# A change to a kernel

A Trainium2 kernel in Tile for eight cores. Each change is traced through the code before it is run; then its result is given, and at the end why.

## The inputs

From the reference program:

~~~python
kernel_name = 'mk_conv_seq_d2_conv_nhwc256_c2f12c'
~~~

The reference program's inputs, by name, type and shape, before any split over the cores:

~~~text
x: bfloat16 [4, 64, 64, 256]
L0_conv_Wf: bfloat16 [256, 32]
L0_conv_bf: bfloat16 [32]
L0_conv_Wg: bfloat16 [256, 32]
L0_conv_bg: bfloat16 [32]
L0_conv_Wh: bfloat16 [256, 128]
L0_conv_bh: bfloat16 [128]
L0_conv_Wo: bfloat16 [128, 256]
L0_conv_bo: bfloat16 [256]
L1_conv_Wq: bfloat16 [256, 256]
L1_conv_Wk: bfloat16 [256, 256]
L1_conv_Wv1: bfloat16 [256, 256]
L1_conv_Wv2: bfloat16 [256, 256]
L1_conv_Wo: bfloat16 [256, 256]
L1_conv_ln_agg_g: bfloat16 [256]
L1_conv_ln_agg_b: bfloat16 [256]
L1_conv_W1: bfloat16 [256, 512]
L1_conv_b1: bfloat16 [512]
L1_conv_W2: bfloat16 [512, 256]
L1_conv_b2: bfloat16 [256]
L1_conv_ln_out_g: bfloat16 [256]
L1_conv_ln_out_b: bfloat16 [256]
~~~

## The kernel

This version passes the check below.

~~~python
import numpy as np
from concourse import bass, mybir
from concourse.libnrt import PhysicalAddress, get_dma_mask_from_physical, logical_to_physical_core_id
from concourse.kernels.custom_comms.operand import DstId, remote_transfer
BF = mybir.dt.bfloat16
F32 = mybir.dt.float32
ALU = mybir.AluOpType
ACTF = mybir.ActivationFunctionType
POOL = mybir.EngineType.Pool
SP = mybir.EngineType.SP
PEE = mybir.EngineType.PE
ACTE = mybir.EngineType.Activation
DVEE = mybir.EngineType.DVE
def input_shard_spec():
    return {"x": (("core_a", "core_b"), None, None, None)}
def _xfer(dst_phys, mask, sem, src, dst):
    pa = PhysicalAddress.from_phys(dst_phys)
    return remote_transfer(
        dst_ids=[DstId(rid=pa.rid, pnc=pa.pnc)], dma_engine_mask=mask, remote_sem=sem.sem, src=src, dst=dst
    )
def _exchange(tc, cc, sem, pairs):
    per = 16 // len(pairs)
    for arm in tc.SwitchCoreId([POOL], n=128):
        me = arm.pa.phys
        free = get_dma_mask_from_physical(me, me ^ 1)
        eng = [e for e in range(16) if free >> e & 1]
        ts = []
        for k, (src, dst) in enumerate(pairs):
            mask = sum(1 << e for e in eng[k * per:(k + 1) * per])
            ts.append(_xfer(me ^ 1, mask, sem, src, dst))
        cc.remote_dma_fused(ts)
    return per * len(pairs)
def _gather_out(tc, cc, sem, src, dst_of_rank, store, acquire):
    for arm in tc.SwitchCoreId([POOL, SP], n=512):
        me = arm.pa.phys
        r = arm.logical % 8
        if r == 0:
            cc.wait_inc(sem, 7 * 8, acquire=acquire)
            store()
            continue
        root = logical_to_physical_core_id(arm.logical - r, arm.node_id_4, trn_type="TRN2")
        free = get_dma_mask_from_physical(me, root)
        eng = [e for e in range(16) if free >> e & 1][:8]
        cc.remote_dma_fused([_xfer(root, sum(1 << e for e in eng), sem, src, dst_of_rank(r))])
RLO, RHI = 2.0 ** -100, 2.0 ** 80
def kernel(tc, ins, outs):
    nc = tc.nc
    out = outs[0]
    hs = [nc.sync.partition_id() % 2, nc.scalar.partition_id() % 2]
    identd = nc.inline_tensor(np.eye(128, dtype=np.float32), name="identd")
    with tc.sbuf_pool(name="flag", bufs=1) as fp:
        flag = fp.tile([128, 8, 16], BF, name="flag")
        bad = fp.tile([128, 1], F32, name="bad")
        _layers(tc, ins, out, hs, identd, flag, bad)
        redo = nc.values_load(bad[0:1, 0:1].bitcast(mybir.dt.int32))
        with tc.If(redo != 0):
            _layers(tc, ins, out, hs, identd, None, None)
def _layers(tc, ins, out, hs, identd, flag, bad):
    nc = tc.nc
    V, S, G, T = nc.vector, nc.scalar, nc.gpsimd, nc.tensor
    safe = flag is None
    NP = 8
    stage = [nc.dram_tensor(f"stage{t}{'s' if safe else ''}", [256, 2, 4, 256], BF) for t in range(NP)]
    from contextlib import ExitStack
    st = ExitStack()
    wp = st.enter_context(tc.sbuf_pool(name="w", bufs=1))
    bigp = st.enter_context(tc.sbuf_pool(name="big", bufs=1))
    sc = ExitStack()
    scp = sc.enter_context(tc.sbuf_pool(name="sc", bufs=1))
    l0 = ExitStack()
    lp = l0.enter_context(tc.sbuf_pool(name="l0", bufs=1, side="right"))
    pp = l0.enter_context(tc.sbuf_pool(name="pp", bufs=4, side="right"))
    xlp = l0.enter_context(tc.sbuf_pool(name="xl", bufs=1, side="right"))
    x = ins["x"]
    xsb = [xlp.tile([128, 16, 256], BF, name=f"xsb{rh}") for rh in range(2)]
    def load_x(rh, t0, t1):
        for ch in range(2):
            eng, h = ((nc.sync, hs[0]), (nc.scalar, hs[1]))[ch]
            o = (h * 32, 32 - h * 32)
            src = x[0, bass.ds(o[rh], 32), bass.ds(o[ch], 32), :].rearrange("(t r) c d -> r c t d", r=2)
            for r in range(2):
                p0 = r * 64 + ch * 32
                eng.dma_start(out=xsb[rh][p0:p0 + 32, t0:t1, :], in_=src[r][:, t0:t1, :])
    load_x(0, 0, 16)
    load_x(1, 0, 16)
    def load(name, shape, src, dt=BF, eng=None):
        early = name in ("identf", "wf1", "wg1", "bfr", "bgr", "wh", "wo0", "bh", "bo", "wq", "wk", "wv1", "wo1", "w2")
        t = (scp if early else wp).tile(shape, dt, name=name)
        (eng or nc.gpsimd).dma_start(out=t[:], in_=src)
        return t
    def w3(k):
        return ins[k][:, :].rearrange("(a p) d -> p a d", p=128)
    def col(k):
        return ins[k][:].rearrange("(a p) -> p a", p=128)
    def row(k):
        return ins[k][:].rearrange("(o d) -> o d", o=1)
    identf = load("identf", [128, 128], identd[:, :], dt=F32)
    wf1 = load("wf1", [128, 2, 32], w3("L0_conv_Wf"))
    wg1 = load("wg1", [128, 2, 32], w3("L0_conv_Wg"))
    bfr = load("bfr", [1, 32], row("L0_conv_bf"))
    bgr = load("bgr", [1, 32], row("L0_conv_bg"))
    wh = load("wh", [128, 2, 128], w3("L0_conv_Wh"))
    wo0 = load("wo0", [128, 256], ins["L0_conv_Wo"][:, :])
    bh = load("bh", [128, 1], ins["L0_conv_bh"][:].rearrange("(d o) -> d o", o=1))
    bo = load("bo", [128, 2], col("L0_conv_bo"))
    wq = load("wq", [128, 2, 256], w3("L1_conv_Wq"))
    wk = load("wk", [128, 2, 256], w3("L1_conv_Wk"))
    wv1 = load("wv1", [128, 2, 256], w3("L1_conv_Wv1"))
    wv2 = load("wv2", [128, 2, 256], w3("L1_conv_Wv2"))
    wo1 = load("wo1", [128, 2, 256], w3("L1_conv_Wo"))
    w1 = load("w1", [128, 2, 512], w3("L1_conv_W1"))
    w2 = load("w2", [128, 4, 256], w3("L1_conv_W2"))
    b1 = load("b1", [128, 4], col("L1_conv_b1"))
    g1 = load("g1", [128, 2], col("L1_conv_ln_agg_g"))
    bb1 = load("bb1", [128, 2], col("L1_conv_ln_agg_b"))
    b2c = load("b2c", [128, 2], col("L1_conv_b2"))
    g2b = load("g2b", [128, 256], row("L1_conv_ln_out_g").to_broadcast([128, 256]))
    b2b = load("b2b", [128, 256], row("L1_conv_ln_out_b").to_broadcast([128, 256]))
    ms = ExitStack()
    ms.enter_context(tc.manual_schedule(engines={PEE, ACTE, DVEE, POOL}))
    ident = wp.tile([128, 128], BF, name="ident")
    V.tensor_copy(ident[:], identf[:])
    wf = scp.tile([128, 2, 4, 32], BF, name="wf")
    wg = scp.tile([128, 2, 4, 32], BF, name="wg")
    V.tensor_copy(wf[:], wf1[:].unsqueeze(2).to_broadcast([128, 2, 4, 32]))
    V.tensor_copy(wg[:], wg1[:].unsqueeze(2).to_broadcast([128, 2, 4, 32]))
    bff = wp.tile([128, 1], F32, name="bff")
    bgf = wp.tile([128, 1], F32, name="bgf")
    bgq = wp.tile([128, 1], F32, name="bgq")
    ones_row = wp.tile([1, 128], BF, name="ones_row")
    V.memset(ones_row[:], 1.0)
    epst = wp.tile([128, 1], F32, name="epst")
    G.memset(epst[:], 1e-5)
    b1f = wp.tile([128, 4], F32, name="b1f")
    bop = wp.tile([128, 2], F32, name="bop")
    idc = wp.tile([128, 2, 256], BF, name="idc")
    wo1c = wp.tile([128, 2, 256], BF, name="wo1c")
    w2c = wp.tile([128, 4, 256], BF, name="w2c")
    def setup_idc():
        V.memset(idc[:], -1.0 / 256.0)
        for a in range(2):
            V.tensor_scalar_add(out=idc[:, a, a * 128:(a + 1) * 128], in0=identf[:], scalar1=-1.0 / 256.0)
    def setup_g():
        V.tensor_copy(g1f[:], g1[:])
        V.tensor_add(out=hb[:], in0=bb1[:], in1=b2c[:])
    def centre(src, dst, n, sm):
        def f1():
            V.reduce_sum(out=sm[:], in_=src[:], axis=mybir.AxisListType.X)
            V.tensor_scalar_mul(out=sm[:], in0=sm[:], scalar1=1.0 / 256.0)
        def f2():
            for k in range(n):
                V.tensor_scalar_sub(out=dst[:, k, :], in0=src[:, k, :], scalar1=sm[:, k:k + 1])
        return [f1, f2]
    g1f = wp.tile([128, 2], F32, name="g1f")
    hb = wp.tile([128, 2], F32, name="hb")
    sm2 = wp.tile([128, 2], F32, name="sm2")
    sm4 = wp.tile([128, 4], F32, name="sm4")
    setup_parts = [setup_idc, setup_g] + centre(wo1, wo1c, 2, sm2) + centre(w2, w2c, 4, sm4)
    Xo = [scp.tile([128, 2, 8, 64], BF, name=f"Xo{q}") for q in range(4)]
    Xt = [scp.tile([128, 2, 8, 64], BF, name=f"Xt{q}") for q in range(4)]
    Xc = bigp.tile([128, 2, 32, 2, 64], BF, name="Xc")
    Xco = bigp.tile([128, 2, 32, 2, 32], BF, name="Xco")
    qT = scp.tile([128, 2, 32, 64], BF, name="qT")
    kT = scp.tile([128, 2, 64, 64], BF, name="kT")
    Bt = bigp.tile([128, 32, 256], BF, name="Bt")
    cc = st.enter_context(
        tc.collective(
            replica_groups=[list(range(8))],
            shared_outs=[t[:] for t in Xt] + [r[:, :, :, :] for r in stage] + ([] if safe else [flag[:]]),
            sems=4 + NP + 1,
        )
    )
    xT = lp.tile([128, 2, 4096], BF, name="xT")
    Fr = lp.tile([128, 4096], BF, name="Fr")
    Gr = lp.tile([128, 2048], BF, name="Gr")
    Vt = lp.tile([128, 32, 130], BF, name="Vt")
    V.memset(Vt[:, :, 128:130], 1.0)
    QB = scp.tile([128, 2, 64, 4, 32], BF, name="QB")
    G.memset(QB[:], 0.0)
    def late_bias():
        ptmp = xtile()
        for a in range(2):
            T.matmul(ptmp[:, a:a + 1], lhsT=wo0[:, a * 128:(a + 1) * 128], rhs=bh[:], start=True, stop=True)
        V.tensor_add(out=bop[:], in0=ptmp[:, 0:2], in1=bo[:])
        ptmp2 = xtile()
        for f in range(4):
            for a in range(2):
                T.matmul(ptmp2[:, f:f + 1], lhsT=w1[:, a, f * 128:(f + 1) * 128], rhs=b2c[:, a:a + 1], start=a == 0, stop=a == 1)
        V.tensor_sub(out=b1f[:], in0=b1[:], in1=ptmp2[:, 0:4])
    def unit(u):
        c0 = u * 512
        def tr():
            pt = xtile(BF, 1024)
            for a in range(2):
                for k in range(4):
                    t = u * 4 + k
                    T.transpose(pt[:, a * 512 + k * 128:a * 512 + (k + 1) * 128], xsb[t // 16][:, t % 16, a * 128:(a + 1) * 128], ident[:])
            pv = pt[:].rearrange("p (a c) -> p a c", a=2)
            if u < 2:
                V.tensor_copy(xT[:, 0, c0:c0 + 512], pv[:, 0])
                S.copy(xT[:, 1, c0:c0 + 512], pv[:, 1])
            else:
                V.tensor_copy(xT[:, :, c0:c0 + 512], pv)
        def fg(w, dst):
            def f():
                pf = xtile()
                for a in range(2):
                    T.matmul(pf[:], lhsT=w[:, a].rearrange("p r d -> p (r d)"), rhs=xT[:, a, c0:c0 + 512], start=a == 0, stop=a == 1)
                if u < 2 and dst is Gr:
                    S.activation(dst[:, c0:c0 + 512], pf[:], ACTF.Identity, bias=bgq[:], scale=0.25)
                elif dst is Fr:
                    V.tensor_scalar_add(out=dst[:, c0:c0 + 512], in0=pf[:], scalar1=bff[:])
                else:
                    V.tensor_scalar(out=dst[:, c0:c0 + 512], in0=pf[:], scalar1=bgf[:], scalar2=0.25, op0=ALU.add, op1=ALU.mult)
            return f
        def v():
            pv = xtile()
            for k in range(4):
                d = c0 + k * 128
                for a in range(2):
                    T.matmul(pv[:, k * 128:(k + 1) * 128], lhsT=xT[:, a, d:d + 128], rhs=wh[:, a, :], start=a == 0, stop=a == 1)
            (S.copy if u < 2 else V.tensor_copy)(Vt[:, u * 4:u * 4 + 4, 0:128], pv[:].rearrange("p (k v) -> p k v", k=4))
        gs = [fg(wg, Gr)] if u < 4 else []
        return [tr, fg(wf, Fr)] + gs + [v]
    psX = l0.enter_context(tc.psum_pool(name="psX", bufs=2))
    psS = l0.enter_context(tc.psum_pool(name="psS", bufs=2))
    psO = l0.enter_context(tc.psum_pool(name="psO", bufs=1))
    def xtile(dt=F32, n=512):
        return psX.tile([128, n], dt, name="xb")
    def proj_qk(w, dst, q, g):
        def f():
            pq = xtile()
            for a in range(2):
                T.matmul(pq[:], lhsT=w[:, a, g * 128:(g + 1) * 128], rhs=Xo[q][:, a].rearrange("p r c -> p (r c)"), start=a == 0, stop=a == 1)
            V.tensor_copy(dst[:, g, q * 8:q * 8 + 8, :].rearrange("p r c -> p (r c)"), pq[:])
        return f
    def spread_q(q, g):
        def f():
            for hh in range(4):
                sl = slice(32 * hh, 32 * hh + 32)
                cp = G.tensor_copy
                if q == 3:
                    cp = (S.copy, S.copy, V.tensor_copy, G.tensor_copy)[hh]
                cp(QB[sl, g, :, hh, q * 8:q * 8 + 8], qT[sl, g, q * 8:q * 8 + 8, :].rearrange("p i l -> p l i"))
        return f
    def proj_b(q, m):
        def f():
            pb = xtile()
            for j in range(2):
                for a in range(2):
                    r = m * 4 + j * 2
                    T.matmul(pb[:, j * 256:(j + 1) * 256], lhsT=Xo[q][:, a, r:r + 2, :].rearrange("p r c -> p (r c)"), rhs=wv1[:, a, :], start=a == 0, stop=a == 1)
            r0 = q * 8 + m * 4
            for k in range(2):
                for rep in range(2):
                    (S.copy if q == 3 else V.tensor_copy)(Bt[64 * rep:64 * rep + 64, r0 + k:r0 + k + 3:2, :], pb[64 * k:64 * k + 64, :].rearrange("p (j d) -> p j d", j=2))
        return f
    def proj_k_other(q, g):
        def f():
            pk = xtile()
            r0 = 32 + q * 8
            for a in range(2):
                T.matmul(pk[:], lhsT=wk[:, a, g * 128:(g + 1) * 128], rhs=Xc[:, a, :, :, r0:r0 + 8].rearrange("p j s r -> p r s j"), start=a == 0, stop=a == 1)
            V.tensor_copy(kT[:, g, r0:r0 + 8, :].rearrange("p r c -> p (r c)"), pk[:])
        return f
    def relayout_other(qt):
        for s in range(2):
            for a in range(2):
                V.tensor_copy(Xc[:, a, :, s, 32 + qt * 8:32 + qt * 8 + 8].rearrange("p j r -> p r j"), Xt[qt][:, a, :, (1 - s) * 32:(1 - s) * 32 + 32])
    def relayout_own(dst, q, a, eng):
        eng(dst[:, a, :, :, q * 8:q * 8 + 8].rearrange("p j s r -> p r s j"), Xo[q][:, a].rearrange("p r (s j) -> p r s j", s=2))
    groups = []
    for qt in range(4):
        k = 0
        while k < 32:
            nk = 2
            groups.append((qt, list(range(k, k + nk))))
            k += nk
    stiles = {}
    def emit_S(n):
        qt, gk = groups[n]
        s = psS.tile([128, 2, 512], F32, name="s")
        for i, kt in enumerate(gk):
            T.matmul(s[:, i, :], lhsT=Fr[:, kt * 128:(kt + 1) * 128], rhs=Gr[:, qt * 512:(qt + 1) * 512], start=True, stop=not safe)
            if safe:
                T.matmul(s[:, i, :], lhsT=ones_row[:], rhs=mrow[:, qt * 512:(qt + 1) * 512], start=False, stop=True)
        stiles[n] = s
    ons, onTs = {}, {}
    def normalise_q(qt, o):
        rD = lp.tile([128, 2, 2, 1], F32, name="rD", bufs=2)
        o4 = o[:, :, 0:258].rearrange("p b (c v) -> p b c v", c=2)
        V.reciprocal(rD[:], o4[:, :, :, 128:129])
        if not safe:
            V.tensor_copy(rall[:, qt * 4:qt * 4 + 4], rD[:].rearrange("p b c o -> p (b c o)"))
        on = lp.tile([128, 2, 2, 128], BF, name="on", bufs=2)
        V.tensor_mul(out=on[:], in0=o4[:, :, :, 0:128], in1=rD[:].to_broadcast([128, 2, 2, 128]))
        ons[qt] = on
    def finish_q(qt):
        q0 = qt * 512
        def f1():
            pt = xtile(BF, 512)
            for c in range(4):
                T.transpose(pt[:, c * 128:(c + 1) * 128], ons[qt][:, c // 2, c % 2, :], ident[:])
            onT = lp.tile([128, 512], BF, name="onT", bufs=2)
            V.tensor_copy(onT[:], pt[:])
            onTs[qt] = onT
        def f2(a):
            def f():
                y = xtile()
                T.matmul(y[:], lhsT=wo0[:, a * 128:(a + 1) * 128], rhs=onTs[qt][:], start=True, stop=True)
                V.scalar_tensor_tensor(out=Xo[qt][:, a].rearrange("p r c -> p (r c)"), in0=y[:], scalar=bop[:, a:a + 1], in1=xT[:, a, q0:q0 + 512], op0=ALU.add, op1=ALU.add)
            return f
        def f3():
            n = _exchange(tc, cc, cc.sems[qt], [(Xo[qt][:], Xt[qt][:])])
            cc.wait_inc(cc.sems[qt], n, acquire=[Xt[qt][:]])
            for a in range(2):
                if qt == 3:
                    relayout_own(Xc, qt, a, S.copy)
                else:
                    relayout_own(Xc, qt, a, G.tensor_copy)
                    relayout_own(Xco, qt, a, G.tensor_copy)
        chain = [[f1], [f2(0)], [f2(1), f3]]
        chain += [[proj_qk(wq, qT, qt, g)] for g in range(2)]
        chain += [[proj_qk(wk, kT, qt, g)] for g in range(2)]
        for g in range(2):
            chain[3 + g].append(spread_q(qt, g))
        bs = [proj_b(qt, m) for m in range(2)]
        return chain, bs
    def other_q(qt):
        return [[lambda: relayout_other(qt)]] + [[proj_k_other(qt, g)] for g in range(2)]
    rall = None if safe else bigp.tile([128, 16], F32, name="rall")
    sched = {}
    mrow = lp.tile([1, 2048], BF, name="mrow") if safe else None
    def row_max():
        for c in range(16):
            mx = lp.tile([128, 8], F32, name="mx", bufs=2)
            for k in range(4):
                s = psS.tile([128, 2, 512], F32, name="s")
                for i in range(2):
                    kb = k * 2 + i
                    T.matmul(s[:, i, :], lhsT=Gr[:, c * 128:(c + 1) * 128], rhs=Fr[:, kb * 512:(kb + 1) * 512], start=True, stop=True)
                V.reduce_max(out=mx[:, k * 2:k * 2 + 2], in_=s[:], axis=mybir.AxisListType.X)
            m1 = lp.tile([128, 1], F32, name="m1", bufs=2)
            V.reduce_max(out=m1[:], in_=mx[:], axis=mybir.AxisListType.X)
            mb = lp.tile([128, 1], BF, name="mb", bufs=2)
            V.tensor_scalar_mul(out=mb[:], in0=m1[:], scalar1=-1.0)
            pm = xtile()
            T.matmul(pm[0:1, 0:128], lhsT=mb[:], rhs=ident[:], start=True, stop=True)
            V.tensor_copy(mrow[:, c * 128:(c + 1) * 128], pm[0:1, 0:128])
    def at(n, fs):
        sched.setdefault(n, []).extend(fs)
    for u in range(2, 0 if safe else 8):
        us = unit(u)
        n0 = (u - 2) * 2
        at(n0, us[:1])
        at(n0 + 1, us[1:])
    at(13, [late_bias])
    for k, f in enumerate(setup_parts):
        at((28, 29, 44, 45, 46, 47)[k], [f])
    for qt in range(3):
        chain, bs = finish_q(qt)
        n0 = 16 * (qt + 1)
        for k, c in enumerate(chain):
            at(n0 + 1 + k, c)
        for k, b in enumerate(bs):
            at(n0 + 9 + k, [b])
        if qt > 0:
            oth = other_q(qt - 1)
            at(n0 + 6, oth[0])
            for k, c in enumerate(oth[1:]):
                at(n0 + 11 + k, c)
    def early_bias():
        pb = xtile()
        for k, r in enumerate((bfr, bgr)):
            rr = scp.tile([1, 4, 32], BF, name=f"brr{k}")
            V.tensor_copy(rr[:], r[:].unsqueeze(1).to_broadcast([1, 4, 32]))
            T.matmul(pb[:, k:k + 1], lhsT=rr[:].rearrange("p a b -> p (a b)"), rhs=ones_row[:, 0:1], start=True, stop=True)
        V.tensor_copy(bff[:], pb[:, 0:1])
        V.tensor_copy(bgf[:], pb[:, 1:2])
        V.tensor_scalar_mul(out=bgq[:], in0=bgf[:], scalar1=0.25)
    u0, u1 = unit(0), unit(1)
    u0[0]()
    early_bias()
    u0[1]()
    u0[2]()
    if safe:
        for f in [u0[3]] + u1 + [f for u in range(2, 8) for f in unit(u)]:
            f()
        row_max()
        emit_S(0)
        emit_S(1)
    else:
        emit_S(0)
        emit_S(1)
        for f in (u1[0], u0[3], u1[1], u1[2]):
            f()
        sched[0].insert(0, u1[3])
    for n, (qt, gk) in enumerate(groups):
        p = pp.tile([128, 2, 512], BF, name="p")
        S.activation(p[:], stiles.pop(n)[:], ACTF.Exp)
        if n + 2 < len(groups):
            emit_S(n + 2)
        if gk[0] == 0:
            o = psO.tile([128, 2, 512], F32, name="o")
        for i, kt in enumerate(gk):
            for c in range(4):
                T.matmul(o[:, c // 2, (c % 2) * 129:(c % 2) * 129 + 129], lhsT=p[:, i, c * 128:(c + 1) * 128], rhs=Vt[:, kt, 0:129], start=kt == 0 and c % 2 == 0, stop=kt == 31 and c % 2 == 1)
        if gk[-1] == 31:
            normalise_q(qt, o)
        for f in sched.get(n, []):
            f()
    chain, last_b = finish_q(3)
    oth = other_q(2)
    oth[0][0]()
    order = [chain[0], oth[1], chain[1], oth[2], chain[2], chain[3], chain[4], chain[5], chain[6]]
    for c in order:
        for f in c:
            f()
    l0.close()
    mp = st.enter_context(tc.sbuf_pool(name="l1", bufs=1, side="right"))
    yp = st.enter_context(tc.sbuf_pool(name="y", bufs=4, side="right"))
    ps2 = st.enter_context(tc.psum_pool(name="ps2", bufs=2))
    ps1 = st.enter_context(tc.psum_pool(name="ps1", bufs=2))
    psH = st.enter_context(tc.psum_pool(name="psH", bufs=1))
    Ct = mp.tile([128, 32, 256], BF, name="Ct")
    E = mp.tile([128, 2, 2, 64, 32], BF, name="E")
    EBs = [mp.tile([128, 2, 2, 2, 128], BF, name=f"EB{k}") for k in range(3)]
    for eb in EBs:
        G.memset(eb[:], 0.0)
    def one(dt=F32, n=512):
        return ps1.tile([128, n], dt, name="one")
    def proj_b_last(m):
        pb = one()
        for j in range(2):
            for a in range(2):
                r = m * 4 + j * 2
                T.matmul(pb[:, j * 256:(j + 1) * 256], lhsT=Xo[3][:, a, r:r + 2, :].rearrange("p r c -> p (r c)"), rhs=wv1[:, a, :], start=a == 0, stop=a == 1)
        for k in range(2):
            for rep in range(2):
                S.copy(Bt[64 * rep:64 * rep + 64, 24 + m * 4 + k:24 + m * 4 + k + 3:2, :], pb[64 * k:64 * k + 64, :].rearrange("p (j d) -> p j d", j=2))
    def proj_k_last(g):
        pk = one()
        for a in range(2):
            T.matmul(pk[:], lhsT=wk[:, a, g * 128:(g + 1) * 128], rhs=Xc[:, a, :, :, 56:64].rearrange("p j s r -> p r s j"), start=a == 0, stop=a == 1)
        S.copy(kT[:, g, 56:64, :].rearrange("p r c -> p (r c)"), pk[:])
    def proj_c(m, eng):
        pc = one()
        for k in range(2):
            j2 = m * 2 + k
            for a in range(2):
                T.matmul(pc[:, k * 256:(k + 1) * 256], lhsT=Xc[:, a, j2].rearrange("p s l -> p (s l)"), rhs=wv2[:, a, :], start=a == 0, stop=a == 1)
        dst = Ct[:, m * 2:m * 2 + 2, :].rearrange("p i d -> p (i d)")
        if eng == 0:
            V.tensor_copy(dst, pc[:])
        else:
            S.copy(dst, pc[:])
    lmax = yp.tile([128, 2048], F32, name="Y")[:, 0:512].rearrange("p (g b j) -> p g b j", g=2, b=4) if safe else None
    sub = None
    def scores(g, lb):
        s = ps2.tile([128, 16, 2, 32], F32, name="two")
        for li in range(16):
            l = lb * 16 + li
            T.matmul(s[:, li].rearrange("p s j -> p (s j)"), lhsT=QB[:, g, l].rearrange("p h i -> p (h i)"), rhs=kT[:, g, l, :], start=True, stop=True)
        dst = E[:, g, :, lb * 16:lb * 16 + 16, :].rearrange("p s l j -> p l s j")
        if safe and sub is None:
            V.tensor_reduce(out=lmax[:, g, lb], in_=s[:].rearrange("p l s j -> p (s j) l"), axis=mybir.AxisListType.X, op=ALU.max)
            return
        if safe:
            d = yp.tile([128, 2048], F32, name="Y")[:, 0:1024].rearrange("p (l j) -> p l j", l=16)
            V.tensor_sub(out=d, in0=s[:].rearrange("p l s j -> p l (s j)"), in1=sub[:, g:g + 1, :].to_broadcast([128, 16, 64]))
            s = d
            dst = E[:, g, :, lb * 16:lb * 16 + 16, :]
            for sp in range(2):
                S.activation(dst[:, sp], s[:, :, sp * 32:sp * 32 + 32], ACTF.Exp, scale=float(1.0 / np.sqrt(32.0)))
            return
        S.activation(dst, s[:], ACTF.Exp, scale=float(1.0 / np.sqrt(32.0)))
    ytiles = {}
    pool_tiles = (0, 2, 3, 4, 5, 6, 8, 9, 10, 12, 13, 14)
    nv = [0]
    def emit_Y(t, pool, lo=0, hi=4):
        pcs = [(j2l, ih) for j2l in range(2) for ih in range(2)]
        k = 3 if t in pool_tiles else 4
        for (j2l, ih) in pcs[k:] if pool else pcs[lo:min(k, hi)]:
            if t > 0 and pool:
                Y = ypp.tile([128, 16, 256], BF, name="Yp")
            else:
                Y = (yp if nv[0] % NR < 4 else y2p).tile([128, 16, 256], BF, name="Y")
                nv[0] += 1
            j2 = t * 2 + j2l
            (G if pool else V).tensor_mul(out=Y[:], in0=Bt[:, ih * 16:ih * 16 + 16, :], in1=Ct[:, j2:j2 + 1, :].to_broadcast([128, 16, 256]))
            ytiles[(t, j2l, ih)] = Y
    Zp = psH.tile([128, 2, 64], F32, name="hbank")
    def zsum(g, lb):
        for li in range(16):
            l = lb * 16 + li
            T.matmul(Zp[:, g], lhsT=ident[:], rhs=E[:, g, :, l, :], start=l == 0, stop=l == 63)
    def open_y():
        nonlocal sp_, y2p, ypp
        sc.close()
        sp_ = st.enter_context(tc.sbuf_pool(name="sm", bufs=2))
        y2p = st.enter_context(tc.sbuf_pool(name="y2", bufs=NR - 4))
        ypp = st.enter_context(tc.sbuf_pool(name="yp", bufs=3))
    NR = 9
    sp_ = y2p = ypp = None
    dgs = {}
    ND = 6
    def emit_EN():
        rb = mp.tile([128, 4, 32 - 2 * ND], BF, name="rb")
        V.tensor_copy(rb[:], rZ[:].rearrange("p (g j) -> p g j", j=32)[:, :, 2 * ND:])
        for gs in range(4):
            e = E[:, gs // 2, gs % 2, :, 2 * ND:]
            V.tensor_mul(out=e, in0=e, in1=rb[:, gs:gs + 1, :].to_broadcast([128, 64, 32 - 2 * ND]))
    def emit_D(t):
        d = sp_.tile([128, 2, 2, 2, 128], BF, name="dg", bufs=2)
        for j2l in range(2):
            for g in range(2):
                for s in range(2):
                    k = g * 64 + s * 32 + t * 2 + j2l
                    S.mul(d[:, j2l, g, s, :], ident[:], rZ[:, k:k + 1])
        dgs[t] = d
    proj_b_last(0)
    proj_b_last(1)
    relayout_other(3)
    for a in range(2):
        relayout_own(Xco, 3, a, G.tensor_copy)
    if not safe:
        scores(0, 0)
        proj_c(0, 0)
        proj_c(1, 0)
        emit_Y(0, False)
        emit_Y(0, True)
        for g in range(2):
            proj_k_last(g)
        scores(0, 1)
        scores(1, 0)
        scores(1, 1)
        zsum(0, 0)
        zsum(0, 1)
        scores(0, 2)
        scores(0, 3)
        scores(1, 2)
        scores(1, 3)
        open_y()
        emit_Y(1, False, 0, 2)
        for g in range(2):
            for lb in range(2 * (1 - g), 4):
                zsum(g, lb)
        for m in range(2, 8):
            proj_c(m, 1)
    else:
        for g in range(2):
            proj_k_last(g)
        for m in range(8):
            proj_c(m, 1)
        for g in range(2):
            for lb in range(4):
                scores(g, lb)
        sub = yp.tile([128, 2048], F32, name="Y")[:, 0:128].rearrange("p (g j) -> p g j", g=2)
        for g in range(2):
            V.tensor_reduce(out=sub[:, g], in_=lmax[:, g].rearrange("p b j -> p j b"), axis=mybir.AxisListType.X, op=ALU.max)
        for g in range(2):
            for lb in range(4):
                scores(g, lb)
        for g in range(2):
            for lb in range(4):
                zsum(g, lb)
        emit_Y(0, False)
        emit_Y(0, True)
        open_y()
        emit_Y(1, False, 0, 2)
    rZ = mp.tile([128, 128], F32, name="rZ")
    V.reciprocal(rZ[:], Zp[:].rearrange("p g j -> p (g j)"))
    emit_Y(1, False, 2, 4)
    emit_D(0)
    eps = 1e-5
    INV = 1.0 / 16.0
    def square(src, ss):
        junk = sp_.tile([128, 256], BF, name="junk", bufs=1)
        S.activation(junk[:], src, ACTF.Square, scale=INV, accum_out=ss)
    def rsqrt(ss):
        rs = sp_.tile([128, 2], F32, name="rs", bufs=4)
        S.activation(rs[:], ss[:], ACTF.Abs_reciprocal_sqrt, bias=epst[:])
        return rs
    def emit_T(t):
        if t >= ND:
            pt = ps1.tile([128, 2, 2, 128], BF, name="one")
            for j2l in range(2):
                for g in range(2):
                    T.transpose(pt[:, j2l, g, :], E[:, g, :, :, t * 2 + j2l].rearrange("p s l -> p (s l)"), ident[:])
            copy_EB(t, pt)
            return
        pt = ps1.tile([128, 2, 2, 128], F32, name="one")
        d = dgs.pop(t)
        for j2l in range(2):
            for g in range(2):
                for s in range(2):
                    T.matmul(pt[64 * s:64 * s + 64, j2l, g, :], lhsT=E[:, g, s, :, t * 2 + j2l], rhs=d[:, j2l, g, s, :], start=True, stop=True)
        copy_EB(t, pt)
    def copy_EB(t, pt):
        eb = EBs[t % 3]
        for s in range(2):
            ps_ = slice(64 * s, 64 * s + 64)
            S.copy(eb[ps_, :, :, s, :], pt[ps_])
    OTs, hns, hnTs, hss, mss, hrs, mrs = {}, {}, {}, {}, {}, {}, {}
    hbank = psH.tile([128, 2, 256], F32, name="hbank")
    mbank = psH.tile([128, 2, 256], F32, name="mbank")
    POs = {}
    NX = 3
    def emit_contr(t, piece):
        if piece == 0:
            POs[t] = ps2.tile([128, 2, 4, 2, 2, 32], F32, name="two")
        PO = POs[t]
        eb = EBs[t % 3]
        j2l, ih = piece // 2, piece % 2
        Y = ytiles.pop((t, j2l, ih))
        for ii in range(16):
            i = ih * 16 + ii
            for g in range(2):
                T.matmul(PO[:, j2l, :, g, :, i:min(i + NX, 32)].rearrange("p h s i -> p s h i"), lhsT=Y[:, ii, g * 128:(g + 1) * 128], rhs=eb[:, j2l, g].rearrange("p s (h i) -> p s h i", h=4)[:, :, :, i:min(i + NX, 32)], start=True, stop=True)
        if piece == 3:
            OT = sp_.tile([128, 2, 2, 64], BF, name="OT")
            for hh in range(4):
                sl = slice(32 * hh, 32 * hh + 32)
                S.copy(OT[sl].rearrange("p g j t -> p j g t"), PO[sl, :, hh].rearrange("p j g s i -> p j g (s i)"))
            OTs[t] = OT
            POs.pop(t)
    def emit_Wo(t):
        OT = OTs.pop(t)
        H = hbank[:, t % 2, :]
        for g in range(2):
            T.matmul(H, lhsT=OT[:, g].rearrange("p j t -> p (j t)"), rhs=wo1c[:, g, :], start=g == 0, stop=False)
        for a in range(2):
            T.matmul(H, lhsT=Xco[:, a, t * 2:t * 2 + 2].rearrange("p j s i -> p (j s i)"), rhs=idc[:, a, :], start=False, stop=a == 1)
        if t % 2 == 0:
            hss[t // 2] = sp_.tile([128, 2], F32, name="hss", bufs=4)
        square(H, hss[t // 2][:, t % 2:t % 2 + 1])
        if t % 2:
            hrs[t // 2] = rsqrt(hss.pop(t // 2))
    def emit_hn(P):
        rs = hrs.pop(P)
        for k in range(2):
            hn = sp_.tile([128, 256], BF, name="hn", bufs=4)
            S.mul(hn[:], hbank[:, k, :], rs[:, k:k + 1])
            hns[P * 2 + k] = hn
    def emit_hT(P):
        hnT = sp_.tile([128, 2, 2, 128], BF, name="hnT", bufs=3)
        hnTs[P] = hnT
        ptr = ps1.tile([128, 2, 2, 128], BF, name="one")
        for k in range(2):
            hn = hns.pop(P * 2 + k)
            for a in range(2):
                T.transpose(ptr[:, a, k, :], hn[:, a * 128:(a + 1) * 128], ident[:])
        for a in range(2):
            S.activation(hnT[:, a], ptr[:, a], ACTF.Identity, bias=hb[:, a:a + 1], scale=g1f[:, a:a + 1])
    Rs, zs = {}, {}
    def emit_M1(P, fp):
        hnT = hnTs[P]
        if fp == 0:
            Rs[P] = sp_.tile([128, 4, 256], BF, name="R")
        R = Rs[P]
        m1 = one()
        for k in range(2):
            f = fp * 2 + k
            for a in range(2):
                T.matmul(m1[:, k * 256:(k + 1) * 256], lhsT=w1[:, a, f * 128:(f + 1) * 128], rhs=hnT[:, a].rearrange("p a b -> p (a b)"), start=a == 0, stop=a == 1)
        for k in range(2):
            f = fp * 2 + k
            S.activation(R[:, f, :], m1[:, k * 256:(k + 1) * 256], ACTF.Relu, bias=b1f[:, f:f + 1])
    def emit_M2(t):
        P, k = t // 2, t % 2
        R, hnT = Rs[P], hnTs[P]
        M = mbank[:, t % 2, :]
        for f in range(4):
            T.matmul(M, lhsT=R[:, f, k * 128:(k + 1) * 128], rhs=w2c[:, f, :], start=f == 0, stop=False)
        for a in range(2):
            T.matmul(M, lhsT=hnT[:, a, k, :], rhs=idc[:, a, :], start=False, stop=a == 1)
        if k == 0:
            mss[P] = sp_.tile([128, 2], F32, name="mss", bufs=4)
        square(M, mss[P][:, k:k + 1])
        if k:
            mrs[P] = rsqrt(mss.pop(P))
    def emit_z(P):
        rs = mrs.pop(P)
        z3 = sp_.tile([128, 2, 256], BF, name="z3", bufs=3)
        z = sp_.tile([128, 2, 256], BF, name="z")
        z2 = z
        for k in range(2):
            S.mul(z[:, k, :], mbank[:, k, :], rs[:, k:k + 1])
        e = V if P == 7 else G
        e.tensor_mul(out=z2[:], in0=z[:], in1=g2b[:].unsqueeze(1).to_broadcast([128, 2, 256]))
        e.tensor_add(out=z3[:], in0=z2[:], in1=b2b[:].unsqueeze(1).to_broadcast([128, 2, 256]))
        zs[P] = z3
        emit_out(P)
    def emit_out(P):
        z3 = zs.pop(P)
        def store():
            for j2l in range(2):
                for s in range(2):
                    p0 = j2l * 64 + s * 32
                    c0 = P * 4 + j2l + s * 32
                    nc.sync.dma_start(out=out[0, 0:32, c0:c0 + 3:2, :], in_=z3[p0:p0 + 32])
            ov = out[:, :, :, :].rearrange("b (p r) (s j) d -> p b r s j d", p=2, s=2)
            sv = stage[P][:, :, :, :].rearrange("(b p r) s j d -> p b r s (j d)", b=4, p=2)
            nc.sync.dma_start(out=ov[0, 1:4, :, :, P * 4:P * 4 + 4, :].rearrange("b r s j d -> b r s (j d)"), in_=sv[0, 1:4])
            for s in range(2):
                nc.sync.dma_start(out=ov[1, :, :, 1 - s, P * 4:P * 4 + 4, :].rearrange("b r j d -> b r (j d)"), in_=sv[1, :, :, s, :])
        def dst_of_rank(r):
            b, hp = r // 2, r % 2
            v = stage[P][b * 64 + hp * 32:b * 64 + hp * 32 + 32, :, :, :]
            return v.rearrange("i s (t j) d -> j s i t d", t=2)
        _gather_out(tc, cc, cc.sems[4 + P], z3[:], dst_of_rank, store, [stage[P][:, :, :, :]])
    emit_T(0)
    emit_D(1)
    N = 16
    def check_range():
        good = mp.tile([128, 144], BF, name="good")
        for v, r in ((good[:, 0:128], rZ[:]), (good[:, 128:144], rall[:])):
            V.tensor_scalar(out=v, in0=r, scalar1=RLO, scalar2=None, op0=ALU.is_ge)
            V.scalar_tensor_tensor(out=v, in0=r, scalar=RHI, in1=v, op0=ALU.is_le, op1=ALU.mult)
        low = mp.tile([128, 1], F32, name="low")
        V.tensor_reduce(out=low[:], in_=good[:], axis=mybir.AxisListType.X, op=ALU.min)
        mine = mp.tile([128, 16], BF, name="mine")
        V.tensor_scalar(out=mine[:], in0=low[:].to_broadcast([128, 16]), scalar1=-1.0, scalar2=1.0, op0=ALU.mult, op1=ALU.add)
        cc.remote_dma_broadcast_einops(flag[:], mine[:], remote_sem=cc.sems[4 + NP], repeat="R p f -> S p R f")
        cc.wait_inc(cc.sems[4 + NP], 16, acquire=[flag[:]])
    tot = mp.tile([128, 1], F32, name="tot")
    ones_f = mp.tile([128, 1], F32, name="ones_f")
    def gather_flags():
        V.tensor_reduce(out=tot[:], in_=flag[:], axis=mybir.AxisListType.XY, op=ALU.max)
        V.memset(ones_f[:], 1.0)
    def all_good():
        p = one()
        T.matmul(p[0:1, 0:1], lhsT=tot[:], rhs=ones_f[:], start=True, stop=True)
        V.tensor_copy(bad[0:1, :], p[0:1, 0:1])
    def ok(P):
        return 0 <= P < N // 2
    for t in range(N + 2):
        even = t % 2 == 0
        P = t // 2
        live = t < N
        if t + 2 < N:
            emit_Y(t + 2, True)
        if t == 3:
            emit_EN()
        if 0 < t and t + 1 < N:
            emit_Y(t + 1, False)
        if t == 2 and not safe:
            check_range()
        if t == 12 and not safe:
            gather_flags()
        if t == N and not safe:
            all_good()
        if live:
            emit_contr(t, 0)
        if t + 1 < N:
            emit_T(t + 1)
        if not even and ok(P - 1) and t < N:
            emit_hT(P - 1)
        if live:
            if t < 8:
                proj_c(8 + t, 1)
            emit_contr(t, 1)
        if t + 2 < ND:
            emit_D(t + 2)
        if 0 <= t - 1 < N:
            emit_Wo(t - 1)
        if even and ok(P - 1):
            emit_hn(P - 1)
        if not even and ok(P - 1):
            emit_M1(P - 1, 0)
        if live:
            emit_contr(t, 2)
        if t == N:
            emit_hT(P - 1)
        if even and ok(P - 2):
            emit_M2(2 * P - 3)
            emit_z(P - 2)
        if not even and ok(P - 1):
            emit_M1(P - 1, 1)
        if live:
            emit_contr(t, 3)
        if not even and ok(P - 1):
            emit_M2(2 * P - 2)
            if t == N + 1:
                emit_M2(2 * P - 1)
                emit_z(P - 1)
    ms.close()
    st.close()
~~~

## The check

Each version is built for the chip and then run in the instruction-level simulator with its race detector on. The run must end, and the outputs must be finite and agree with the reference within bounds. A version can fail by a data race, a semaphore race, a deadlock, NaN or inf, wrong values, a read of memory that it has not written, or a refusal by the build. The simulator fills memory that was never written with NaN and refuses most reads of bytes that still belong to an earlier tile. Tile gives a tile its slot at its first write; tiles of one tag take their slots in the order in which the code first writes them, while other ready work may be reordered; a deadlock over slots is found when the kernel is built.

## Change 1, to the kernel above

~~~diff
--- before.py
+++ after.py
@@ -81,7 +81,8 @@
             for r in range(2):
                 p0 = r * 64 + ch * 32
                 eng.dma_start(out=xsb[rh][p0:p0 + 32, t0:t1, :], in_=src[r][:, t0:t1, :])
-    load_x(0, 0, 16)
+    load_x(0, 0, 4)
+    load_x(0, 4, 16)
     load_x(1, 0, 16)
     def load(name, shape, src, dt=BF, eng=None):
         early = name in ("identf", "wf1", "wg1", "bfr", "bgr", "wh", "wo0", "bh", "bo", "wq", "wk", "wv1", "wo1", "w2")
@@ -196,7 +197,7 @@
                     t = u * 4 + k
                     T.transpose(pt[:, a * 512 + k * 128:a * 512 + (k + 1) * 128], xsb[t // 16][:, t % 16, a * 128:(a + 1) * 128], ident[:])
             pv = pt[:].rearrange("p (a c) -> p a c", a=2)
-            if u < 2:
+            if u < 1:
                 V.tensor_copy(xT[:, 0, c0:c0 + 512], pv[:, 0])
                 S.copy(xT[:, 1, c0:c0 + 512], pv[:, 1])
             else:
@@ -206,7 +207,7 @@
                 pf = xtile()
                 for a in range(2):
                     T.matmul(pf[:], lhsT=w[:, a].rearrange("p r d -> p (r d)"), rhs=xT[:, a, c0:c0 + 512], start=a == 0, stop=a == 1)
-                if u < 2 and dst is Gr:
+                if u < 1 and dst is Gr:
                     S.activation(dst[:, c0:c0 + 512], pf[:], ACTF.Identity, bias=bgq[:], scale=0.25)
                 elif dst is Fr:
                     V.tensor_scalar_add(out=dst[:, c0:c0 + 512], in0=pf[:], scalar1=bff[:])
@@ -219,7 +220,7 @@
                 d = c0 + k * 128
                 for a in range(2):
                     T.matmul(pv[:, k * 128:(k + 1) * 128], lhsT=xT[:, a, d:d + 128], rhs=wh[:, a, :], start=a == 0, stop=a == 1)
-            (S.copy if u < 2 else V.tensor_copy)(Vt[:, u * 4:u * 4 + 4, 0:128], pv[:].rearrange("p (k v) -> p k v", k=4))
+            V.tensor_copy(Vt[:, u * 4:u * 4 + 4, 0:128], pv[:].rearrange("p (k v) -> p k v", k=4))
         gs = [fg(wg, Gr)] if u < 4 else []
         return [tr, fg(wf, Fr)] + gs + [v]
     psX = l0.enter_context(tc.psum_pool(name="psX", bufs=2))
@@ -290,10 +291,10 @@
         rD = lp.tile([128, 2, 2, 1], F32, name="rD", bufs=2)
         o4 = o[:, :, 0:258].rearrange("p b (c v) -> p b c v", c=2)
         V.reciprocal(rD[:], o4[:, :, :, 128:129])
+        on = lp.tile([128, 2, 2, 128], BF, name="on", bufs=2)
+        V.tensor_mul(out=on[:], in0=o4[:, :, :, 0:128], in1=rD[:].to_broadcast([128, 2, 2, 128]))
         if not safe:
             V.tensor_copy(rall[:, qt * 4:qt * 4 + 4], rD[:].rearrange("p b c o -> p (b c o)"))
-        on = lp.tile([128, 2, 2, 128], BF, name="on", bufs=2)
-        V.tensor_mul(out=on[:], in0=o4[:, :, :, 0:128], in1=rD[:].to_broadcast([128, 2, 2, 128]))
         ons[qt] = on
     def finish_q(qt):
         q0 = qt * 512
@@ -347,6 +348,11 @@
             pm = xtile()
             T.matmul(pm[0:1, 0:128], lhsT=mb[:], rhs=ident[:], start=True, stop=True)
             V.tensor_copy(mrow[:, c * 128:(c + 1) * 128], pm[0:1, 0:128])
+    ptiles = {}
+    def do_exp(n):
+        p = pp.tile([128, 2, 512], BF, name="p")
+        S.activation(p[:], stiles.pop(n)[:], ACTF.Exp)
+        ptiles[n] = p
     def at(n, fs):
         sched.setdefault(n, []).extend(fs)
     for u in range(2, 0 if safe else 8):
@@ -378,7 +384,15 @@
         V.tensor_copy(bff[:], pb[:, 0:1])
         V.tensor_copy(bgf[:], pb[:, 1:2])
         V.tensor_scalar_mul(out=bgq[:], in0=bgf[:], scalar1=0.25)
+    hot = scp.tile([128, 512], BF, name="hot")
+    V.memset(hot[:], 0.5)
+    def warm(n, pool=None, name="s"):
+        w = (pool or psS).tile([128, 2, 512] if pool is None else [128, 1, 512], F32, name=name)
+        for k in range(n):
+            T.matmul(w[:, k % 2 if pool is None else 0, :], lhsT=hot[:, 0:128], rhs=hot[:], start=True, stop=True)
     u0, u1 = unit(0), unit(1)
+    if not safe:
+        warm(8)
     u0[0]()
     early_bias()
     u0[1]()
@@ -392,12 +406,14 @@
     else:
         emit_S(0)
         emit_S(1)
+        do_exp(0)
         for f in (u1[0], u0[3], u1[1], u1[2]):
             f()
         sched[0].insert(0, u1[3])
     for n, (qt, gk) in enumerate(groups):
-        p = pp.tile([128, 2, 512], BF, name="p")
-        S.activation(p[:], stiles.pop(n)[:], ACTF.Exp)
+        if n not in ptiles:
+            do_exp(n)
+        p = ptiles.pop(n)
         if n + 2 < len(groups):
             emit_S(n + 2)
         if gk[0] == 0:
@@ -411,8 +427,8 @@
             f()
     chain, last_b = finish_q(3)
     oth = other_q(2)
-    oth[0][0]()
-    order = [chain[0], oth[1], chain[1], oth[2], chain[2], chain[3], chain[4], chain[5], chain[6]]
+    W = lambda n: [lambda: warm(n)]
+    order = [W(5), chain[0], W(2), chain[1], chain[2], oth[0], W(2), oth[1], oth[2], chain[3], chain[4], chain[5], chain[6]]
     for c in order:
         for f in c:
             f()
@@ -524,10 +540,11 @@
     for a in range(2):
         relayout_own(Xco, 3, a, G.tensor_copy)
     if not safe:
+        proj_c(0, 0)
+        emit_Y(0, False, 0, 2)
         scores(0, 0)
-        proj_c(0, 0)
-        proj_c(1, 0)
-        emit_Y(0, False)
+        proj_c(1, 1)
+        emit_Y(0, False, 2, 4)
         emit_Y(0, True)
         for g in range(2):
             proj_k_last(g)
@@ -578,8 +595,8 @@
         junk = sp_.tile([128, 256], BF, name="junk", bufs=1)
         S.activation(junk[:], src, ACTF.Square, scale=INV, accum_out=ss)
     def rsqrt(ss):
-        rs = sp_.tile([128, 2], F32, name="rs", bufs=4)
-        S.activation(rs[:], ss[:], ACTF.Abs_reciprocal_sqrt, bias=epst[:])
+        rs = sp_.tile([128, 2], F32, name="rs", bufs=6)
+        S.activation(rs[:, 0:ss.shape[-1]], ss[:], ACTF.Abs_reciprocal_sqrt, bias=epst[:])
         return rs
     def emit_T(t):
         if t >= ND:
@@ -601,6 +618,7 @@
         for s in range(2):
             ps_ = slice(64 * s, 64 * s + 64)
             S.copy(eb[ps_, :, :, s, :], pt[ps_])
+    N = 16
     OTs, hns, hnTs, hss, mss, hrs, mrs = {}, {}, {}, {}, {}, {}, {}
     hbank = psH.tile([128, 2, 256], F32, name="hbank")
     mbank = psH.tile([128, 2, 256], F32, name="mbank")
@@ -621,7 +639,7 @@
             OT = sp_.tile([128, 2, 2, 64], BF, name="OT")
             for hh in range(4):
                 sl = slice(32 * hh, 32 * hh + 32)
-                S.copy(OT[sl].rearrange("p g j t -> p j g t"), PO[sl, :, hh].rearrange("p j g s i -> p j g (s i)"))
+                (V.tensor_copy if t == N - 1 and hh > 1 else S.copy)(OT[sl].rearrange("p g j t -> p j g t"), PO[sl, :, hh].rearrange("p j g s i -> p j g (s i)"))
             OTs[t] = OT
             POs.pop(t)
     def emit_Wo(t):
@@ -634,7 +652,9 @@
         if t % 2 == 0:
             hss[t // 2] = sp_.tile([128, 2], F32, name="hss", bufs=4)
         square(H, hss[t // 2][:, t % 2:t % 2 + 1])
-        if t % 2:
+        if t >= N - 2:
+            hrs[t] = rsqrt(hss[t // 2][:, t % 2:t % 2 + 1])
+        elif t % 2:
             hrs[t // 2] = rsqrt(hss.pop(t // 2))
     def emit_hn(P):
         rs = hrs.pop(P)
@@ -642,6 +662,31 @@
             hn = sp_.tile([128, 256], BF, name="hn", bufs=4)
             S.mul(hn[:], hbank[:, k, :], rs[:, k:k + 1])
             hns[P * 2 + k] = hn
+    def emit_hn1(t):
+        hn = sp_.tile([128, 256], BF, name="hn", bufs=4)
+        S.mul(hn[:], hbank[:, t % 2, :], hrs.pop(t)[:, 0:1])
+        hns[t] = hn
+    def emit_hT1(t):
+        hnT = sp_.tile([128, 2, 2, 128], BF, name="hnT", bufs=3)
+        hnTs[t] = hnT
+        ptr = ps1.tile([128, 2, 128], BF, name="one")
+        hn = hns.pop(t)
+        for a in range(2):
+            T.transpose(ptr[:, a, :], hn[:, a * 128:(a + 1) * 128], ident[:])
+        for a in range(2):
+            V.tensor_scalar(out=hnT[:, a, 0], in0=ptr[:, a], scalar1=g1f[:, a:a + 1], scalar2=hb[:, a:a + 1], op0=ALU.mult, op1=ALU.add)
+    def emit_M11(t):
+        R = sp_.tile([128, 4, 256], BF, name="R")
+        Rs[t] = R
+        m1 = one()
+        for f in range(4):
+            for a in range(2):
+                T.matmul(m1[:, f * 128:(f + 1) * 128], lhsT=w1[:, a, f * 128:(f + 1) * 128], rhs=hnTs[t][:, a, 0], start=a == 0, stop=a == 1)
+        for f in range(4):
+            if f % 2:
+                S.activation(R[:, f, 0:128], m1[:, f * 128:(f + 1) * 128], ACTF.Relu, bias=b1f[:, f:f + 1])
+            else:
+                V.tensor_scalar(out=R[:, f, 0:128], in0=m1[:, f * 128:(f + 1) * 128], scalar1=b1f[:, f:f + 1], scalar2=0.0, op0=ALU.add, op1=ALU.max)
     def emit_hT(P):
         hnT = sp_.tile([128, 2, 2, 128], BF, name="hnT", bufs=3)
         hnTs[P] = hnT
@@ -668,17 +713,33 @@
             S.activation(R[:, f, :], m1[:, k * 256:(k + 1) * 256], ACTF.Relu, bias=b1f[:, f:f + 1])
     def emit_M2(t):
         P, k = t // 2, t % 2
-        R, hnT = Rs[P], hnTs[P]
+        solo = t >= N - 2
+        R, hnT = (Rs[t], hnTs[t]) if solo else (Rs[P], hnTs[P])
+        c = 0 if solo else k
         M = mbank[:, t % 2, :]
         for f in range(4):
-            T.matmul(M, lhsT=R[:, f, k * 128:(k + 1) * 128], rhs=w2c[:, f, :], start=f == 0, stop=False)
+            T.matmul(M, lhsT=R[:, f, c * 128:(c + 1) * 128], rhs=w2c[:, f, :], start=f == 0, stop=False)
         for a in range(2):
-            T.matmul(M, lhsT=hnT[:, a, k, :], rhs=idc[:, a, :], start=False, stop=a == 1)
+            T.matmul(M, lhsT=hnT[:, a, c, :], rhs=idc[:, a, :], start=False, stop=a == 1)
         if k == 0:
             mss[P] = sp_.tile([128, 2], F32, name="mss", bufs=4)
         square(M, mss[P][:, k:k + 1])
+        if solo:
+            mrs[t] = rsqrt(mss[P][:, k:k + 1])
+        elif k:
+            mrs[P] = rsqrt(mss.pop(P))
+    zl = []
+    def emit_z1(t):
+        k = t % 2
+        if k == 0:
+            zl.append(sp_.tile([128, 2, 256], BF, name="z3", bufs=3))
+        z3 = zl[0]
+        z = sp_.tile([128, 2, 256], BF, name="z")
+        V.scalar_tensor_tensor(out=z[:, 0], in0=mbank[:, k, :], scalar=mrs.pop(t)[:, 0:1], in1=g2b[:], op0=ALU.mult, op1=ALU.mult)
+        V.tensor_add(out=z3[:, k], in0=z[:, 0], in1=b2b[:])
         if k:
-            mrs[P] = rsqrt(mss.pop(P))
+            zs[t // 2] = z3
+            emit_out(t // 2)
     def emit_z(P):
         rs = mrs.pop(P)
         z3 = sp_.tile([128, 2, 256], BF, name="z3", bufs=3)
@@ -686,7 +747,7 @@
         z2 = z
         for k in range(2):
             S.mul(z[:, k, :], mbank[:, k, :], rs[:, k:k + 1])
-        e = V if P == 7 else G
+        e = V if P == 6 else G
         e.tensor_mul(out=z2[:], in0=z[:], in1=g2b[:].unsqueeze(1).to_broadcast([128, 2, 256]))
         e.tensor_add(out=z3[:], in0=z2[:], in1=b2b[:].unsqueeze(1).to_broadcast([128, 2, 256]))
         zs[P] = z3
@@ -711,7 +772,6 @@
         _gather_out(tc, cc, cc.sems[4 + P], z3[:], dst_of_rank, store, [stage[P][:, :, :, :]])
     emit_T(0)
     emit_D(1)
-    N = 16
     def check_range():
         good = mp.tile([128, 144], BF, name="good")
         for v, r in ((good[:, 0:128], rZ[:]), (good[:, 128:144], rall[:])):
@@ -734,7 +794,7 @@
         V.tensor_copy(bad[0:1, :], p[0:1, 0:1])
     def ok(P):
         return 0 <= P < N // 2
-    for t in range(N + 2):
+    for t in range(N):
         even = t % 2 == 0
         P = t // 2
         live = t < N
@@ -748,8 +808,6 @@
             check_range()
         if t == 12 and not safe:
             gather_flags()
-        if t == N and not safe:
-            all_good()
         if live:
             emit_contr(t, 0)
         if t + 1 < N:
@@ -764,14 +822,16 @@
             emit_D(t + 2)
         if 0 <= t - 1 < N:
             emit_Wo(t - 1)
+        if t == N - 1:
+            emit_hn1(N - 2)
         if even and ok(P - 1):
             emit_hn(P - 1)
         if not even and ok(P - 1):
             emit_M1(P - 1, 0)
         if live:
             emit_contr(t, 2)
-        if t == N:
-            emit_hT(P - 1)
+        if t == N - 1:
+            emit_hT1(N - 2)
         if even and ok(P - 2):
             emit_M2(2 * P - 3)
             emit_z(P - 2)
@@ -781,8 +841,20 @@
             emit_contr(t, 3)
         if not even and ok(P - 1):
             emit_M2(2 * P - 2)
-            if t == N + 1:
-                emit_M2(2 * P - 1)
-                emit_z(P - 1)
+    emit_M11(N - 2)
+    emit_Wo(N - 1)
+    emit_hn1(N - 1)
+    warm(2, ps1, "one")
+    emit_M2(N - 3)
+    emit_z(6)
+    emit_hT1(N - 1)
+    warm(1, ps1, "one")
+    emit_M2(N - 2)
+    emit_M11(N - 1)
+    emit_z1(N - 2)
+    if not safe:
+        all_good()
+    emit_M2(N - 1)
+    emit_z1(N - 1)
     ms.close()
     st.close()
~~~

### Trace

1. The diff, hunk by hunk.
   - `load_x(0, 0, 16)` splits into t 0:4 and 4:16 of `xsb[0]`.
   - `unit` moves the u=1 evacuations, and every `Vt` one, to VectorE.
   - `normalise_q` writes `rall` after `on`.
   - `do_exp`/`ptiles` run the first Exp ahead of the loop.
   - New `hot` [128,512] BF in `scp`; `warm` multiplies it into PSUM tag "s" (`psS`) or "one" (`ps1`).
   - `order` after the attention loop is changed, with warms added.
   - `proj_c(0, 0)` and two Y pieces move before `scores(0, 0)`.
   - `rs` goes to 6 buffers and accepts a one-column source.
   - `N = 16` moves up; half of the last `OT` copies go to VectorE.
   - New single-tile tail: `emit_hn1`, `emit_hT1`, `emit_M11`, solo `emit_M2`, `emit_z1`.
   - The loop becomes `range(N)`, with a written-out tail containing two `warm(…, ps1, "one")` calls.

2. Split load. The source view is r c t d, so `src[r][:, 0:4, :]` and `[:, 4:16, :]` cover t 0..15 once, with the same partitions p0..p0+31. Unit 0 transposes t 0..3 and unit 1 t 4..7. Each byte has one writer, and nothing is left unwritten.

3. Unit copies and `rall`. VectorE may read PSUM and write SBUF. The u=1 copy takes the branch `V.tensor_copy(xT[:, :, c0:c0 + 512], pv)`, already used for u≥2. For u=1 and Gr the final branch adds `bgf` and multiplies by 0.25, equal to scale 0.25 with `bgq`. `rall` still reads a written `rD`. These close.

4. Early Exp and "s" slots. Two buffers: warm(8), s0, s1, then s2 in the loop. The warm tile has no reader, so its slot is free after its last matmul. s2 needs s0 read, and `do_exp(0)` reads it earlier. At n=0 `ptiles` already holds 0, so nothing pops twice; at n=127 `stiles.pop(127)` finds what n=125 emitted. `pp` holds 4.

5. New `order`. Does `oth[1]` still follow `oth[0]`? Yes: `relayout_other(2)` is emitted after chain[2] and before both `proj_k_other` calls. The wait for `Xt[2]` sits in `finish_q(2)`'s f3, scheduled at n=51, long before. Warm(5) and W(2) use `psS`, still open ahead of `l0.close()`.

6. Y reorder. `proj_c(0, 0)` writes Ct rows 0,1, which are j2 = 0,1 for t=0. `emit_Y(0, False, 0, 2)` emits pieces 0 and 1; the next call emits `pcs[2:min(3,4)]`, piece 2; the pool call emits piece 3. All four exist. `Xc` is complete, since `relayout_other(3)` and the own relayouts precede.

7. Tail indices. At t=15: `emit_hT(6)`, `emit_Wo(14)` sets hss[7] and hrs[14], `emit_hn1(14)`, `emit_M1(6, 0)`, `emit_hT1(14)`, `emit_M1(6, 1)`, `emit_contr(15, 3)`, `emit_M2(12)`. After it: M11(14), Wo(15), hn1(15), M2(13), z(6), hT1(15), M2(14), M11(15), z1(14), M2(15), z1(15). Keys 14 and 15 cannot meet P keys 0..7. `rs` column 1 is unwritten for solo tiles, but only `[:, 0:1]` is read. M2 solo uses c=0, the half that hT1 and M11 wrote.

8. Tail slots and banks. R[15] with two buffers needs R[6] read, and M2(13) comes earlier. hnT with three holds 6, 14, 15. `mbank` column half 0 is rewritten by M2(14) after `emit_z(6)` read it. Each `first_mm` clears bits of the whole bank, as the Trainium skill's PSUM page states, but only closed groups are there. M11's four groups also close one by one. `emit_z1` has one PSUM tensor input, legal for VectorE.

9. Space. `hot` adds 1024 B to `scp`. With `scp` near 84,400 B, left side 9,200 + 41,024, l1 about 40,000 and y 32,768, the sum is about 207,400. After `open_y`, sm (about 20,400), y2 (40,960) and yp (24,576) give about 208,900, and `rs` adds only two tiny slots. That later phase already fitted, at about 4 KiB below the limit of about 208 KiB, so growth is not the problem.

10. Lifetime of `hot`. It is `hot = scp.tile([128, 512], BF, name="hot")`. Who reads it last? The tail has `warm(2, ps1, "one")` and `warm(1, ps1, "one")`, both `lhsT=hot[:, 0:128], rhs=hot[:]`. But `open_y()` does `sc.close()`, closing `scp`, before the t loop, in both the normal and safe branches. Then `sm`, `y2` and `yp` open on the same left side. Their total, about 85,900 B, exceeds `scp`'s 84,400 B, so `hot`'s bytes lie under some new tile whatever its offset. Every other `scp` tile (QB, kT, wk, wv1, Xo) has its last use before `open_y`; the later code uses `wp` copies such as `wo1c`, `w2c`, `ident`.

11. What follows? Tile releases a tile only after all its accessors, and `hot`'s accessors include the tail warms. A tile of `y2`, `yp` or `sm` over those bytes must wait for that release. The engines are under `manual_schedule`, so TensorE reaches the tail warms only after `emit_contr` for t=1..15, which reads Y tiles from y2/yp, and after `emit_Wo`/`emit_M2`, which rest on `sm` tiles. So the new tile waits for the warm, and the warm stands behind matmuls that wait for the new tile: a cycle, on every schedule.

12. Could it instead read overwritten bytes? If the release were fixed at pool close, warm would read bytes owned by a Y or sm tile, which the simulator refuses. That would be a stale read. The printed lines do not show how the builder treats a tile touched after close, but a release depending on all accessors favours the cycle.

13. Weighing: steps 2 to 9 close. Step 10 is certain, met on the build of the first `_layers` call. The forecast is a slot deadlock found at build, with a stale read as the second candidate.

Verdict before the run: it deadlocks (chance of passing: 4 in 100).

### Result

The version deadlocked.

~~~text
concourse.bass_interp.DeadlockException: Deadlock detected!
Core 0, ins I-2393, BassTilePoolBoundary (release boundary of pool sc) from kernel.py::515 deadlocked waiting for instruction I-11324, InstMatmult from kernel.py::392 to complete in instruction I-2393
Core 0, ins I-2393, BassTilePoolBoundary (release boundary of pool sc) from kernel.py::515 deadlocked waiting for instruction I-12309, InstMatmult from kernel.py::392 to complete in instruction I-2393
Core 0, ins I-2394, BassTilePoolBoundary (alloc boundary of pool sm) from kernel.py::516 deadlocked waiting for instruction I-2393, BassTilePoolBoundary (release boundary of pool sc) from kernel.py::515 to complete in instruction I-2394
Core 0, ins I-2397, BassTilePoolBoundary (alloc boundary of pool y2) from kernel.py::517 deadlocked waiting for instruction I-2393, BassTilePoolBoundary (release boundary of pool sc) from kernel.py::515 to complete in instruction I-2397
Core 0, ins I-2400, BassTilePoolBoundary (alloc boundary of pool yp) from kernel.py::518 deadlocked waiting for instruction I-2393, BassTilePoolBoundary (release boundary of pool sc) from kernel.py::515 to complete in instruction I-2400
Core 0, ins I-2404, InstTensorTensor from kernel.py::506 deadlocked waiting for instruction I-2397, BassTilePoolBoundary (alloc boundary of pool y2) from kernel.py::517 to complete in instruction I-2404
Core 0, ins I-2406, InstTensorTensor from kernel.py::506 deadlocked waiting for instruction I-2397, BassTilePoolBoundary (alloc boundary of pool y2) from kernel.py::517 to complete in
~~~

## Trying a fix

Steps 10 and 11 found it. I-2393 is the release of pool `sc`; I-11324 and I-12309 are matmuls of `warm`, reading `hot`. `sm`, `y2` and `yp` wait behind I-2393. The repair must give `hot` a pool open through the tail: `wp`.

~~~diff
--- before.py
+++ after.py
@@ -385,5 +385,5 @@
         V.tensor_copy(bgf[:], pb[:, 1:2])
         V.tensor_scalar_mul(out=bgq[:], in0=bgf[:], scalar1=0.25)
-    hot = scp.tile([128, 512], BF, name="hot")
+    hot = wp.tile([128, 512], BF, name="hot")
     V.memset(hot[:], 0.5)
     def warm(n, pool=None, name="s"):
~~~

`wp` closes only at `st.close()`, so the release of `sc` no longer waits for a tail matmul. Before `open_y` the total stays the same; afterwards it grows by 1,024 B, to about 210,240 B of about 212,800 B. The other `scp` tiles have their last use before `open_y`. The tail has not yet run, so a fault there could be hidden, but its slots, indices and banks recount cleanly. Chance of passing: 89 in 100.

The patched version passed the check.

The pass confirms that moving `hot` to `wp` frees the release of `sc`, and that the total still fits and no second fault shows in the tail; the patched version was not run on a chip. The patch cures the fault. It keeps the whole change and gives up only 1,024 B per partition after `open_y()`. The hunks were tested together, so the pass proves none of them alone.

## Why change 1 failed

The rule, taken from the message: a pool's release boundary waits for every access to its tiles, those written after the close included, and the pools opened in its place wait for that boundary. Before the change there was no `hot`, and the printed uses of `scp` tiles all precede `open_y()`, so the release of `sc` had no late reader to wait for.

On a chip. The build stops while the instructions are being ordered, so no program exists and nothing reaches a chip.

The trace in hindsight. The forecast was right. Steps 10 and 11 decided it: the late reads of `hot` after `sc.close()`, then the circle through Y tiles and TensorE order. One detail is false: step 4 speaks of n=127 and n=125, but `groups` holds 4 × 16 = 64 entries, so the last is n=63, whose tile n=61 emitted. Its conclusion that every pop finds its tile still holds.

Step 11 argued from tiles lying over `hot`'s bytes. The message shows the wait one level up, at the pool boundaries, so the overlap arithmetic of step 10 was not needed.

Step 12 weighed a stale read as the alternative; the message settles it for the wait. The patched version passes the check, which agrees with the conclusions of steps 2 to 9.

To carry over. When a change adds a tile to a pool that is closed partway through the kernel, list every later use of that tile, helper calls included. A use written after the close, on an engine that `manual_schedule` keeps in order, behind work that needs the pools opened in its place, deadlocks the build.
